# A change to a kernel

A Trainium2 kernel in Tile for eight cores. Each change is traced through the code before it is run; then its result is given, and at the end why.

## The inputs

From the reference program:

~~~python
kernel_name = 'mk_prb_d1_jaxref_r4_5e4d83'
~~~

The reference program's inputs, by name, type and shape, before any split over the cores:

~~~text
L0_attn_x: bfloat16 [2, 1024, 512]
L0_attn_Wq: bfloat16 [512, 512]
L0_attn_Wk: bfloat16 [512, 512]
L0_attn_Wv: bfloat16 [512, 512]
L0_attn_Wg: bfloat16 [512, 512]
L0_attn_Wo: bfloat16 [512, 512]
L0_attn_gamma: bfloat16 [512]
L0_attn_beta: bfloat16 [512]
L0_ffn_up_kernel: bfloat16 [512, 2048]
L0_ffn_up_bias: bfloat16 [2048]
L0_ffn_down_kernel: bfloat16 [2048, 512]
L0_ffn_down_bias: bfloat16 [512]
~~~

## The kernel

This version passes the check below. Parts that the changes do not touch are left out, as marked.

~~~python
import concourse.bass as bass
import concourse.tile as tile
from concourse import mybir
BF = mybir.dt.bfloat16
F32 = mybir.dt.float32
I16 = mybir.dt.int16
A = mybir.AluOpType
ACT = mybir.ActivationFunctionType
X = mybir.AxisListType.X
D = 512
EPS = 1e-5
_CORES8 = ("core_a", "core_b", "hbm")
def input_shard_spec():
    head = (("core_b", "hbm"), None)
    return {
        "L0_attn_Wq": head,
        "L0_attn_Wk": head,
        "L0_attn_Wv": head,
        "L0_attn_Wg": head,
        "L0_ffn_up_kernel": (None, _CORES8),
        "L0_ffn_down_kernel": (_CORES8, None),
    }
def kernel(tc: tile.TileContext, ins: dict, outs: list) -> None:
# ... lines 24 to 26 left out
    V, S, P, T = nc.vector, nc.scalar, nc.gpsimd, nc.tensor
# ... lines 28 to 31 left out
    ):
        def mk(shape, dt, name):
            return sb.tile(shape, dt, name=name)
        wup = mk([128, 8, 1024], BF, "wup")
        wdn = mk([128, 2, 8, 512], BF, "wdn")
        yr = mk([128, 8, 128], BF, "yr")
# ... lines 38 to 42 left out
        ) as cc:
# ... lines 44 to 49 left out
            for nm in ("g", "v", "k", "q"):
                wn[nm] = mk([128, 512], BF, "wn_" + nm)
            def load_w(eng, nm):
                eng.dma_start(out=wn[nm][:], in_=ins["L0_attn_W" + nm][:, :])
            xb = mk([128, 8, 512], BF, "xb")
            def load_x(n0, n1):
                nc.sync.dma_start(
                    out=xb[:, n0:n1, :],
                    in_=x[bass.ds(bidx, 1), 128 * n0:128 * n1, :].rearrange("o (n p) d -> p (o n) d", p=128),
                )
# ... lines 60 to 84 left out
            L = mk([128, 4, 32], BF, "Lmat")
# ... lines 86 to 101 left out
            H = mk([128, 8], BF, "Hmat")
# ... lines 103 to 105 left out
            P.affine_select(out=H[:], in_=H[:], compare_op=A.is_ge, fill=0.0, base=15,
                            pattern=[[16, 8]], channel_multiplier=-1)
            cm = mk([128, 4, 32], I16, "cmask")
            P.memset(cm[:], 1)
            cmask = mk([128, 8, 32], I16, "cmask8")
            for g in range(4):
                P.affine_select(out=cm[32 * g:32 * g + 32, 0, :], in_=cm[32 * g:32 * g + 32, 0, :],
                                compare_op=A.is_ge, fill=0, base=0, pattern=[[1, 32]], channel_multiplier=-1)
            V.tensor_copy(cmask[:], cm[:, 0:1, :].to_broadcast([128, 8, 32]))
            onesm = mk([128, 128], BF, "onesm")
            P.memset(onesm[:], 1.0)
            Asb = []
            for h in range(4):
                a = mk([128, 8, 32], BF, f"A{h}")
                P.memset(a[:], 0.0)
                Asb.append(a)
            nhalf = mk([128, 2], F32, "nhalf")
            P.memset(nhalf[:], -0.5)
            sel = mk([3, 128], BF, "sel")
# ... lines 125 to 129 left out
            dd1 = mk([128, 32, 16], F32, "dd1")
            M0 = mk([128, 32, 17], F32, "M0")
            M1 = mk([128, 32, 4, 4], F32, "M1")
            P.memset(dd0[:, :, 16:17], 0.0)
            P.memset(dd1[:, :, 15:16], 0.0)
            P.memset(M0[:, :, 16:17], 0.0)
            def quant(pq, wt, G, tag):
                am = mk([128, G, 4], F32, tag + "am")
                V.tensor_reduce(out=am[:], in_=pq, axis=X, op=A.max, apply_absolute_value=True)
                yield
                ab = mk([128, G, 4], BF, tag + "ab")
                V.tensor_scalar(out=ab[:], in0=am[:], scalar1=1e-30, scalar2=None, op0=A.max)
                yield
                sc4 = mk([128, G, 4], BF, tag + "sc4")
                V.tensor_scalar(out=sc4[:].bitcast(I16), in0=ab[:].bitcast(I16), scalar1=0x7F80, scalar2=None,
                                op0=A.bitwise_and)
                yield
                inv = mk([128, G, 4], BF, tag + "inv")
                V.tensor_scalar(out=inv[:].bitcast(I16), in0=sc4[:].bitcast(I16), scalar1=-1, scalar2=0x7F00 + 0x100,
                                op0=A.mult, op1=A.add)
                yield
                def over_rows(t):
                    return t[:].unsqueeze(2).to_broadcast([128, G, 32, 4])
                xs = mk([128, G, 32, 4], BF, tag + "xs")
                V.tensor_tensor(out=xs[:], in0=wt, in1=over_rows(inv), op=A.mult)
                yield
                pe = mk([128, G, 32, 4], BF, tag + "pe")
                V.tensor_scalar(out=pe[:].bitcast(I16), in0=xs[:].bitcast(I16), scalar1=0x7F80, scalar2=None,
                                op0=A.bitwise_and)
                yield
                V.tensor_scalar(out=xs[:].bitcast(I16), in0=xs[:].bitcast(I16), scalar1=1, scalar2=None,
                                op0=A.bitwise_or)
                yield
                V.tensor_scalar(out=pe[:], in0=pe[:], scalar1=1.0, scalar2=96.0, op0=A.max, op1=A.mult)
                yield
                V.tensor_tensor(out=xs[:], in0=xs[:], in1=pe[:], op=A.add)
                yield
                V.tensor_tensor(out=xs[:], in0=xs[:], in1=pe[:], op=A.subtract)
                yield
                V.tensor_scalar(out=xs[:], in0=xs[:], scalar1=6.0, scalar2=-6.0, op0=A.min, op1=A.max)
                yield
                sc = mk([128, G, 4], BF, tag + "sc")
                V.tensor_scalar(out=sc[:], in0=sc4[:], scalar1=0.25, scalar2=None, op0=A.mult)
                yield
                qf = mk([128, G, 128], BF, tag + "qf")
                V.tensor_tensor(out=qf[:].rearrange("p g (j b) -> p g j b", j=32), in0=xs[:],
                                in1=over_rows(sc), op=A.mult)
                yield qf
            def steps(g, n):
                for _ in range(n):
                    r = next(g)
                return r
            def evac(eng, out, in_):
                if eng is S:
                    S.copy(out=out, in_=in_)
                else:
                    eng.tensor_copy(out, in_)
# ... lines 187 to 204 left out
            psum = {}
            def w_mean(nm):
                junk = mk([128, 512], BF, "junk" + nm)
                sm = mk([128, 1], F32, "wsum" + nm)
                S.activation(out=junk[:], in_=wn[nm][:], func=ACT.Copy, accum_out=sm[:])
                mean[nm] = mk([128, 1], BF, "wnm" + nm)
                P.tensor_scalar(out=mean[nm][:], in0=sm[:], scalar1=-1.0 / D, scalar2=None, op0=A.mult)
            def w_transpose(nm):
                p_w = pw.tile([128, 4, 128], F32, name="p_w", tag="w")
                for kt in range(4):
                    T.matmul(p_w[:, kt, :], lhsT=wn[nm][:, 128 * kt:128 * kt + 128], rhs=ident[:], start=True, stop=False)
                    T.matmul(p_w[:, kt, :], lhsT=mean[nm][:].to_broadcast([128, 128]), rhs=ident[:], start=False, stop=True)
                psum["w" + nm] = p_w
            def w_evac(nm):
                S.activation(out=wT[:, :, wT_at[nm], :], in_=psum["w" + nm][:], func=ACT.Copy,
                             scale=-1.0 if nm == "g" else 1.0)
            def x_transpose(n):
                p_x = pt.tile([128, 4, 128], BF, name="p_x", tag="tr")
                for kt in range(4):
                    T.transpose(p_x[:, kt, :], xb[:, n, 128 * kt:128 * kt + 128], ident[:])
                psum["x", n] = p_x
            def x_evac(n, eng):
                evac(eng, xT[:, :, 128 * n:128 * n + 128], psum["x", n][:])
            def gram(n0):
                p_gm = pw.tile([128, 2, 129], F32, name="p_gm", tag="w")
                for i in range(2):
                    n = n0 + i
                    for kt in range(4):
                        xs = xT[:, kt, 128 * n:128 * n + 128]
                        T.matmul(p_gm[:, i, 0:128], lhsT=xs, rhs=xs, start=kt == 0, stop=kt == 3)
                    for kt in range(4):
                        xs = xT[:, kt, 128 * n:128 * n + 128]
                        T.matmul(p_gm[:, i, 128:129], lhsT=xs, rhs=onesm[:, 0:1], start=kt == 0, stop=kt == 3)
                psum["gm", n0] = p_gm
            def gram_read(n0):
                p_gm = psum["gm", n0]
                for i in range(2):
                    n = n0 + i
                    dj = mk([128, 128], F32, f"dj{n}")
                    V.scalar_tensor_tensor(out=dj[:], in0=p_gm[:, i, 0:128], scalar=1.0 / D, in1=ident[:],
                                           op0=A.mult, op1=A.mult, accum_out=ss[:, n:n + 1])
                V.tensor_copy(sx[:, n0:n0 + 2], p_gm[:, :, 128])
            def halves(hf):
                return slice(512 * hf, 512 * hf + 512), slice(4 * hf, 4 * hf + 4)
            def rstd(hf):
                _, n4 = halves(hf)
                V.scalar_tensor_tensor(out=m2[:, n4], in0=sx[:, n4], scalar=1.0 / (D * D), in1=sx[:, n4],
                                       op0=A.mult, op1=A.mult)
                V.scalar_tensor_tensor(out=ss[:, n4], in0=ss[:, n4], scalar=EPS, in1=m2[:, n4], op0=A.add,
                                       op1=A.subtract)
                lv = mk([128, 4], F32, f"lv{hf}")
                S.activation(out=lv[:], in_=ss[:, n4], func=ACT.Ln)
                S.activation(out=rs[:, n4], in_=lv[:], func=ACT.Exp, scale=-0.5)
                V.scalar_tensor_tensor(out=rs2[:, n4], in0=rs[:, n4], scalar=32.0 ** -0.5, in1=rs[:, n4],
                                       op0=A.mult, op1=A.mult)
            def vg(n):
                p_vg = pm.tile([128, 256], F32, name="p_vg", tag="mm")
                for kt in range(4):
                    T.matmul(p_vg[:], lhsT=xT[:, kt, 128 * n:128 * n + 128],
                             rhs=wT[:, kt, 2:4, :].rearrange("p a b -> p (a b)"), start=kt == 0, stop=kt == 3)
                psum["vg", n] = p_vg
            def vg_read(n, eng):
                p_vg = psum["vg", n]
                S.activation(out=ez[:, n, :], in_=p_vg[:, 128:256], func=ACT.Exp, scale=rs[:, n:n + 1])
                if eng is S:
                    S.activation(out=vt[:, n, :], in_=p_vg[:, 0:128], func=ACT.Copy, scale=rs2[:, n:n + 1])
                else:
                    eng.tensor_scalar(out=vt[:, n, :], in0=p_vg[:, 0:128], scalar1=rs2[:, n:n + 1], scalar2=None,
                                      op0=A.mult)
            def gate(hf):
                _, n4 = halves(hf)
                V.tensor_scalar(out=ez[:, n4, :], in0=ez[:, n4, :], scalar1=1e18, scalar2=None, op0=A.min)
                S.activation(out=gt[:, n4, :], in_=ez[:, n4, :], func=ACT.Ln, bias=1.0)
            def decay(hf):
                p_b = pm.tile([128, 512], F32, name="p_b", tag="mm")
                for i in range(4):
                    T.matmul(p_b[:, 128 * i:128 * i + 128], lhsT=gt[:, 4 * hf + i, :],
                             rhs=L[:].rearrange("p a b -> p (a b)"), start=True, stop=True)
                p_h = pm.tile([128, 4, 8], F32, name="p_h", tag="mm")
                for i in range(4):
                    T.matmul(p_h[:, i, :], lhsT=gt[:, 4 * hf + i, :], rhs=H[:], start=True, stop=True)
                psum["b", hf] = p_b
                psum["h", hf] = p_h
            def decay_read(hf):
                sl, _ = halves(hf)
                S.activation(out=en[:, sl], in_=psum["b", hf][:], func=ACT.Exp, scale=1.0)
                S.activation(out=ep[:, sl], in_=psum["b", hf][:], func=ACT.Exp, scale=-1.0)
                V.tensor_copy(hs[:, 32 * hf:32 * hf + 32], psum["h", hf][:].rearrange("p a b -> p (a b)"))
            def qk(nm, hf):
                sl, _ = halves(hf)
                p_qk = pw.tile([128, 512], F32, name="p_qk", tag="w")
                for kt in range(4):
                    T.matmul(p_qk[:], lhsT=wT[:, kt, wT_at[nm], :], rhs=xT[:, kt, sl], start=kt == 0, stop=kt == 3)
                psum[nm, hf] = p_qk
            def qk_read(nm, hf):
                sl, _ = halves(hf)
                dst, e = (k1, en) if nm == "k" else (q1, ep)
                V.scalar_tensor_tensor(out=dst[:, sl], in0=e[:, sl], scalar=1e30, in1=psum[nm, hf][:],
                                       op0=A.min, op1=A.mult)
            def k_transpose(hf):
                p_kt = pt.tile([128, 4, 128], BF, name="p_kt", tag="tr")
                for i in range(4):
                    n = 4 * hf + i
                    T.transpose(p_kt[:, i, :], k1[:, 128 * n:128 * n + 128], ident[:])
                psum["kt", hf] = p_kt
            def k_evac(hf):
                _, n4 = halves(hf)
                S.copy(out=kt_[:, n4, :], in_=psum["kt", hf][:])
# ... lines 313 to 315 left out
            xnT = mk([128, 4, 256], BF, "xnT")
            def own_stats():
                for t in range(2):
                    st = mk([128, 6], F32, f"sto{t}")
                    V.bn_stats(out=st[:], in_=xo[:, t, :])
                    V.bn_aggr(out=mvo[:, t, :], in_=st[:])
                veo = mk([128, 2], F32, "veo")
                V.tensor_scalar(out=veo[:], in0=mvo[:, :, 1], scalar1=EPS, scalar2=None, op0=A.add)
                P.tensor_tensor(out=rso[:], in0=veo[:], in1=nhalf[:], op=A.pow)
                P.tensor_tensor(out=r2[:], in0=rso[:], in1=rso[:], op=A.mult)
            xn = [mk([128, 4, 32, 4], BF, f"xn{t}") for t in range(2)]
            def own_norm(t):
                V.tensor_scalar(out=xn[t][:], in0=xo[:, t, :].rearrange("p (k b j) -> p k j b", j=32, b=4),
                                scalar1=mvo[:, t, 0:1], scalar2=rso[:, t:t + 1], op0=A.subtract, op1=A.mult)
            def own_transpose(t):
                p_x = pt.tile([128, 4, 128], BF, name="p_xn", tag="tr")
                for i in range(4):
                    T.transpose(p_x[:, i, :], xn[t][:, i].rearrange("p a b -> p (a b)"), ident[:])
                psum["xn", t] = p_x
            def own_evac(t, eng):
                evac(eng, xnT[:, :, 128 * t:128 * t + 128], psum["xn", t][:])
            ub = mk([128, 16], F32, "ub")
# ... lines 338 to 342 left out
            def vectors():
                V.tensor_copy(ubp[:], ubr[:].rearrange("p (h b j) -> p h j b", j=32, b=4))
                p_g = pt.tile([128, 24], BF, name="p_g", tag="tr")
                for fh in range(2):
                    T.transpose(p_g[:, 8 * fh:8 * fh + 8], ubp[:, fh].rearrange("p a b -> p (a b)"), ident[0:8, 0:8])
                T.transpose(p_g[:, 16:24], gbr[:], ident[0:8, 0:8])
                V.tensor_copy(ub[:], p_g[:, 0:16])
                V.tensor_copy(gf[:], p_g[:, 16:20])
                V.tensor_copy(gb[:].rearrange("p c t -> p t c"), p_g[:, 16:24].rearrange("p (t c) -> p t c", t=2))
            def wo_transpose(ot):
                p_w = pt.tile([128, 4, 128], BF, name="p_wo", tag="tr")
                for ct in range(4):
                    T.transpose(p_w[:, ct, :], wo_n[:, ot, 128 * ct:128 * ct + 128], ident[:])
                psum["wo", ot] = p_w
            def wo_evac(ot, eng):
                evac(eng, woT[:, :, 128 * ot:128 * ot + 128], psum["wo", ot][:])
            def wo_gamma():
                for ct in range(4):
                    V.tensor_scalar(out=wgT[:, ct, :], in0=woT[:, ct, :], scalar1=gf[:, ct:ct + 1], scalar2=None,
                                    op0=A.mult)
            def wo_rows():
                p_c = pm.tile([2, 512], F32, name="p_c", tag="mm")
                for ct in range(4):
                    T.matmul(p_c[:], lhsT=gb[:, ct, :], rhs=woT[:, ct, :], start=ct == 0, stop=ct == 3)
                V.tensor_copy(cb[0:2, :], p_c[:])
            hT = mk([128, 16, 256], BF, "hT")
            def up(ft):
                r, fh = ft // 2, ft % 2
                p_u = pm.tile([128, 256], F32, name="p_u", tag="mm")
                for i in range(4):
                    o = i * 256 + fh * 128
                    T.matmul(p_u[:], lhsT=wup[:, r, o:o + 128], rhs=xnT[:, i, :], start=i == 0, stop=i == 3)
                S.activation(out=hT[:, ft, :], in_=p_u[:], func=ACT.Gelu_apprx_tanh,
                             bias=ub[:, 8 * fh + r:8 * fh + r + 1])
            with tc.manual_schedule(engines={mybir.EngineType.PE, mybir.EngineType.DVE, mybir.EngineType.Activation}):
                with tc.psum_pool(name="pw", bufs=2) as pw, tc.psum_pool(name="pq", bufs=2) as pq:
                    wt_up = mk([128, 8, 32, 4], BF, "wt_up")
                    p_up = pq.tile([128, 8, 128], BF, name="p_up", tag="q")
                    up_src = p_up[:].rearrange("p g (b j) -> p g b j", j=32)
                    for nh in range(2):
                        for kt in range(4):
                            T.transpose(p_up[:, 4 * nh + kt, :], up_n[:, kt, 128 * nh:128 * nh + 128], ident[:])
                        g4 = slice(4 * nh, 4 * nh + 4)
                        S.copy(out=wt_up[:, g4].rearrange("p g j b -> p g b j"), in_=up_src[:, g4])
                    qu = quant(up_src, wt_up[:], 8, "u")
                    w_mean("g")
                    w_mean("v")
                    x_transpose(0)
                    x_transpose(1)
                    steps(qu, 4)
                    x_evac(0, V)
                    x_evac(1, S)
                    w_transpose("g")
                    w_transpose("v")
                    w_evac("g")
                    w_mean("k")
                    w_evac("v")
                    w_mean("q")
                    steps(qu, 2)
                    x_transpose(2)
                    x_transpose(3)
                    x_evac(2, V)
                    x_evac(3, S)
                    steps(qu, 2)
                    w_transpose("k")
                    w_evac("k")
                    gram(0)
                    x_transpose(4)
                    x_transpose(5)
                    w_transpose("q")
                    steps(qu, 2)
                    x_evac(4, V)
                    x_evac(5, S)
                    w_evac("q")
                    steps(qu, 2)
                    gram_read(0)
                    gram(2)
                    x_transpose(6)
                    x_transpose(7)
                    x_evac(6, V)
                    x_evac(7, S)
                    u_qf = steps(qu, 1)
                    gram_read(2)
                    rstd(0)
                    vg(0)
                    vg(1)
                    pb_up = pq.tile([128, 4, 256], BF, name="pb_up", tag="q")
                    for kt in range(4):
                        for nh in range(2):
                            T.transpose(pb_up[:, kt, 128 * nh:128 * nh + 128], u_qf[:, 4 * nh + kt, :], ident[:])
                    upq = mk([128, 4, 2, 32, 4], BF, "upq")
                    pbv = pb_up[:].rearrange("p i (h b j) -> p i h j b", j=32, h=2)
                    for i in range(4):
                        evac(V if i % 2 else S, upq[:, i], pbv[:, i])
                    inc_u = cc.remote_dma_broadcast_einops(
                        wup[:], upq[:].rearrange("p i h j b -> p (i h j b)"), remote_sem=cc.sems[0],
                        repeat="R p c -> S p R c")
                    cc.wait_inc(cc.sems[0], inc_u, acquire=[wup[:]])
                    gram(4)
                    gram(6)
                    wt_dn = mk([128, 8, 32, 4], BF, "wt_dn")
                    p_dn = pq.tile([128, 8, 128], BF, name="p_dn", tag="q")
                    dn_src = p_dn[:].rearrange("p g (b j) -> p g b j", j=32)
                    for dq in range(4):
                        for fh in range(2):
                            T.transpose(p_dn[:, 2 * dq + fh, :], dn_n[:, fh, 128 * dq:128 * dq + 128], ident[:])
                    qd = [quant(dn_src[:, 4 * ch:4 * ch + 4], wt_dn[:, 4 * ch:4 * ch + 4], 4, f"d{ch}") for ch in range(2)]
                    for n in range(2):
                        vg_read(n, V)
                    gram_read(4)
                    gram_read(6)
                    rstd(1)
                    qk("k", 0)
                    vg(2)
                    vg(3)
                    for n in range(2, 4):
                        vg_read(n, V)
                    qk("q", 0)
                    gate(0)
                    steps(qd[0], 4)
                    decay(0)
                    decay_read(0)
                    own_stats()
                    vg(4)
                    vg(5)
                    vg_read(4, S)
                    vg_read(5, S)
                    qk_read("k", 0)
                    for ch in range(2):
                        S.copy(out=wt_dn[:, 4 * ch:4 * ch + 4].rearrange("p g j b -> p g b j"),
                               in_=dn_src[:, 4 * ch:4 * ch + 4])
                    qk_read("q", 0)
                    vg(6)
                    vg(7)
                    k_transpose(0)
                    vg_read(6, V)
                    vg_read(7, V)
                    k_evac(0)
                    gate(1)
                    own_norm(0)
                    own_norm(1)
                    steps(qd[1], 4)
                    decay(1)
                    decay_read(1)
                    qk("k", 1)
                    qk("q", 1)
                    dd = mk([128, 32], F32, "dd")
                    hv = hs[:].rearrange("p (c t) -> p c t", t=2)
                    ds = mk([128, 31], F32, "dsum")
                    V.tensor_tensor(out=ds[:], in0=hv[:, 0:31, 1], in1=hv[:, 1:32, 0], op=A.add)
                    S.activation(out=dd[:, 0:31], in_=ds[:], func=ACT.Exp, scale=-1.0)
                    P.tensor_copy(dd0[:, :, 0:16], dd[:, 0:16].unsqueeze(1).to_broadcast([128, 32, 16]))
                    P.tensor_copy(dd1[:, :, 0:15], dd[:, 16:31].unsqueeze(1).to_broadcast([128, 32, 15]))
                    qk_read("k", 1)
                    qk_read("q", 1)
                    own_transpose(0)
                    own_transpose(1)
                    own_evac(0, S)
                    own_evac(1, V)
                    k_transpose(1)
                    k_evac(1)
                    vectors()
                with tc.psum_pool(name="pg", bufs=1) as pg:
                    GL = pg.tile([128, 4, 2, 8, 32], F32, name="GL")
                    for c in range(32):
                        n, s = c // 4, c % 4
                        for h in range(4):
                            hp = slice(32 * h, 32 * h + 32)
                            cs = slice(32 * c, 32 * c + 32)
                            T.matmul(GL[32 * s:32 * s + 32, h, 0, n, :], lhsT=k1[hp, cs], rhs=q1[hp, cs],
                                     start=True, stop=True)
                    for c in range(32):
                        n, s = c // 4, c % 4
                        sp = slice(32 * s, 32 * s + 32)
                        for h in range(4):
                            hp = slice(32 * h, 32 * h + 32)
                            T.matmul(GL[hp, s, 1, n, :], lhsT=kt_[sp, n, hp], rhs=vt[sp, n, hp], start=True, stop=True)
                    for q in range(4):
                        o0 = M0[:, :, 0:16].rearrange("p v (n s) -> p v n s", s=4)[:, :, :, q].rearrange("p v n -> p n v")
                        evac(V if q % 2 else S, o0, GL[:, q, 1, 0:4])
                    for q in range(4):
                        evac(V if q % 2 else S, M1[:, :, :, q].rearrange("p v n -> p n v"), GL[:, q, 1, 4:8])
                    for h in range(4):
                        V.copy_predicated(Asb[h][:], cmask[:], GL[:, h, 0])
                    up(0)
                    up(1)
                    T0 = mk([128, 32, 17], BF, "T0")
                    T1 = mk([128, 32, 16], BF, "T1")
                    V.tensor_tensor_scan(out=T0[:].rearrange("p a b -> p (a b)"),
                                         data0=M0[:].rearrange("p a b -> p (a b)"),
                                         data1=dd0[:].rearrange("p a b -> p (a b)"), initial=0.0, op0=A.add, op1=A.mult)
                    V.tensor_tensor(out=M1[:, :, 0, 0], in0=M1[:, :, 0, 0], in1=T0[:, :, 15], op=A.add)
                    V.tensor_tensor_scan(out=T1[:].rearrange("p a b -> p (a b)"),
                                         data0=M1[:].rearrange("p a b c -> p (a b c)"),
                                         data1=dd1[:].rearrange("p a b -> p (a b)"), initial=0.0, op0=A.add, op1=A.mult)
                    for c in range(32):
                        n, s = c // 4, c % 4
                        sp = slice(32 * s, 32 * s + 32)
                        for h in range(4):
                            hp = slice(32 * h, 32 * h + 32)
                            T.matmul(GL[hp, s, 0, n, :], lhsT=vt[sp, n, hp], rhs=Asb[h][sp, n, :], start=n == 0, stop=False)
                    p_k = pt.tile([1, 1], F32, name="p_k", tag="tr")
                    tc.keep_in_program_order(
                        T.matmul(p_k[:], lhsT=onesm[:, 0:1], rhs=onesm[:, 0:1], start=True, stop=True))
                    mark = mk([1, 1], F32, "mark")
                    marked = S.copy(out=mark[:], in_=p_k[:])
                    up(2)
                    up(3)
                    for c in range(1, 32):
                        n, s = c // 4, c % 4
                        cs = slice(32 * c, 32 * c + 32)
                        for h in range(4):
                            hp = slice(32 * h, 32 * h + 32)
                            m = T.matmul(GL[hp, s, 0, n, :],
                                         lhsT=T0[hp, :, c - 1] if c < 17 else T1[hp, :, c - 17],
                                         rhs=q1[hp, cs], start=False, stop=n == 7)
                            if c <= 4:
                                tc.add_manual_dep(m.ins, marked.ins.name, mybir.DependencyInfo(
                                    mybir.DependencyClass.Sync, mybir.DependencyReason.DATA),
                                    reason="row tiles of one bank in turn")
                    steps(qd[0], 8)
                    d_qf = [steps(qd[0], 1), None]
                    y = mk([128, 8, 4, 32], BF, "y")
                    for s in range(4):
                        evac(V if s % 2 else S, y[:, :, s, :], GL[:, s, 0])
                inc_y = cc.remote_dma_broadcast_einops(yr[:], y[:].rearrange("p n s t -> p (n s t)"),
                                                       remote_sem=cc.sems[3], rearrange="R p (S t) -> S p R t")
                cc.wait_inc(cc.sems[3], inc_y, acquire=[yr[:]])
                with tc.psum_pool(name="po", bufs=1) as po:
                    dnq = [mk([128, 512], BF, f"dnq{ch}") for ch in range(2)]
                    inc_d = [None, None]
                    def dn_send(ch):
                        pb = pt.tile([128, 2, 256], BF, name="pb_dn", tag="tr")
                        for fh in range(2):
                            for dq in range(2):
                                T.transpose(pb[:, fh, 128 * dq:128 * dq + 128], d_qf[ch][:, 2 * dq + fh, :], ident[:])
                        S.copy(out=dnq[ch][:], in_=pb[:].rearrange("p a b -> p (a b)"))
                        inc_d[ch] = cc.remote_dma_broadcast_einops(wdn[:, ch], dnq[ch][:], remote_sem=cc.sems[1 + ch],
                                                                   repeat="R p c -> S p R c")
                    dn_send(0)
# ... lines 583 to 596 left out
                    p_m = pt.tile([1, 256], F32, name="p_m", tag="tr")
                    p_s = pt.tile([128, 2, 2], F32, name="p_s", tag="tr")
# ... lines 599 to 620 left out
                    for t in range(2):
                        p_o = po.tile([128, 512], F32, name=f"p_o{t}")
# ... lines 623 to 628 left out
                    p_d = [po.tile([128, 512], F32, name=f"p_d{t}") for t in range(2)]
                    for ch in range(2):
                        cc.wait_inc(cc.sems[1 + ch], inc_d[ch], acquire=[wdn[:, ch]])
                        cs = slice(256 * ch, 256 * ch + 256)
                        for t in range(2):
# ... lines 634 to 641 left out
                            inc_o = cc.remote_dma_broadcast_einops(gath[:, :, t, cs], res[:, t, cs],
                                                                   remote_sem=cc.sems[4 + k], repeat="R p c -> S p R c")
                            cc.wait_inc(cc.sems[4 + k], inc_o, acquire=[gath[:, :, t, cs]])
                            nc.sync.dma_start(out=out[t, :, cs].rearrange("(r p) d -> p r d", p=128),
                                              in_=gath[:, :, t, cs])
~~~

## The check

Each version is built for the chip and then run in the instruction-level simulator with its race detector on. The run must end, and the outputs must be finite and agree with the reference within bounds. A version can fail by a data race, a semaphore race, a deadlock, NaN or inf, wrong values, a read of memory that it has not written, or a refusal by the build. The simulator fills memory that was never written with NaN and refuses most reads of bytes that still belong to an earlier tile. Tile gives a tile its slot at its first write; tiles of one tag take their slots in the order in which the code first writes them, while other ready work may be reordered; a deadlock over slots is found when the kernel is built.

## Change 1, to the kernel above

~~~diff
--- before.py
+++ after.py
@@ -114,11 +114,8 @@
             V.tensor_copy(cmask[:], cm[:, 0:1, :].to_broadcast([128, 8, 32]))
             onesm = mk([128, 128], BF, "onesm")
             P.memset(onesm[:], 1.0)
-            Asb = []
-            for h in range(4):
-                a = mk([128, 8, 32], BF, f"A{h}")
-                P.memset(a[:], 0.0)
-                Asb.append(a)
+            Asb = mk([128, 4, 8, 32], BF, "Asb")
+            P.memset(Asb[:], 0.0)
             nhalf = mk([128, 2], F32, "nhalf")
             P.memset(nhalf[:], -0.5)
             sel = mk([3, 128], BF, "sel")
@@ -135,8 +132,10 @@
             P.memset(M0[:, :, 16:17], 0.0)
             def quant(pq, wt, G, tag):
                 am = mk([128, G, 4], F32, tag + "am")
-                V.tensor_reduce(out=am[:], in_=pq, axis=X, op=A.max, apply_absolute_value=True)
-                yield
+                g = G // len(pq)
+                for k, part in enumerate(pq):
+                    V.tensor_reduce(out=am[:, g * k:g * k + g], in_=part, axis=X, op=A.max, apply_absolute_value=True)
+                    yield
                 ab = mk([128, G, 4], BF, tag + "ab")
                 V.tensor_scalar(out=ab[:], in0=am[:], scalar1=1e-30, scalar2=None, op0=A.max)
                 yield
@@ -228,22 +227,20 @@
             def gram(n0):
                 p_gm = pw.tile([128, 2, 129], F32, name="p_gm", tag="w")
                 for i in range(2):
-                    n = n0 + i
                     for kt in range(4):
-                        xs = xT[:, kt, 128 * n:128 * n + 128]
+                        xs = xT[:, kt, 128 * (n0 + i):128 * (n0 + i) + 128]
                         T.matmul(p_gm[:, i, 0:128], lhsT=xs, rhs=xs, start=kt == 0, stop=kt == 3)
                     for kt in range(4):
-                        xs = xT[:, kt, 128 * n:128 * n + 128]
+                        xs = xT[:, kt, 128 * (n0 + i):128 * (n0 + i) + 128]
                         T.matmul(p_gm[:, i, 128:129], lhsT=xs, rhs=onesm[:, 0:1], start=kt == 0, stop=kt == 3)
                 psum["gm", n0] = p_gm
             def gram_read(n0):
-                p_gm = psum["gm", n0]
                 for i in range(2):
                     n = n0 + i
                     dj = mk([128, 128], F32, f"dj{n}")
-                    V.scalar_tensor_tensor(out=dj[:], in0=p_gm[:, i, 0:128], scalar=1.0 / D, in1=ident[:],
+                    V.scalar_tensor_tensor(out=dj[:], in0=psum["gm", n0][:, i, 0:128], scalar=1.0 / D, in1=ident[:],
                                            op0=A.mult, op1=A.mult, accum_out=ss[:, n:n + 1])
-                V.tensor_copy(sx[:, n0:n0 + 2], p_gm[:, :, 128])
+                V.tensor_copy(sx[:, n0:n0 + 2], psum["gm", n0][:, :, 128])
             def halves(hf):
                 return slice(512 * hf, 512 * hf + 512), slice(4 * hf, 4 * hf + 4)
             def rstd(hf):
@@ -257,23 +254,28 @@
                 S.activation(out=rs[:, n4], in_=lv[:], func=ACT.Exp, scale=-0.5)
                 V.scalar_tensor_tensor(out=rs2[:, n4], in0=rs[:, n4], scalar=32.0 ** -0.5, in1=rs[:, n4],
                                        op0=A.mult, op1=A.mult)
-            def vg(n):
-                p_vg = pm.tile([128, 256], F32, name="p_vg", tag="mm")
-                for kt in range(4):
-                    T.matmul(p_vg[:], lhsT=xT[:, kt, 128 * n:128 * n + 128],
-                             rhs=wT[:, kt, 2:4, :].rearrange("p a b -> p (a b)"), start=kt == 0, stop=kt == 3)
-                psum["vg", n] = p_vg
-            def vg_read(n, eng):
-                p_vg = psum["vg", n]
-                S.activation(out=ez[:, n, :], in_=p_vg[:, 128:256], func=ACT.Exp, scale=rs[:, n:n + 1])
-                if eng is S:
-                    S.activation(out=vt[:, n, :], in_=p_vg[:, 0:128], func=ACT.Copy, scale=rs2[:, n:n + 1])
-                else:
-                    eng.tensor_scalar(out=vt[:, n, :], in0=p_vg[:, 0:128], scalar1=rs2[:, n:n + 1], scalar2=None,
-                                      op0=A.mult)
+            def vg(n0):
+                p_vg = pm.tile([128, 2, 256], F32, name="p_vg", tag="mm")
+                for i in range(2):
+                    n = n0 + i
+                    for kt in range(4):
+                        T.matmul(p_vg[:, i, :], lhsT=xT[:, kt, 128 * n:128 * n + 128],
+                                 rhs=wT[:, kt, 2:4, :].rearrange("p a b -> p (a b)"), start=kt == 0, stop=kt == 3)
+                psum["vg", n0] = p_vg
+            def vg_read(n0):
+                p_vg = psum["vg", n0]
+                for i in range(2):
+                    n = n0 + i
+                    S.activation(out=ez[:, n, :], in_=p_vg[:, i, 128:256], func=ACT.Exp, scale=rs[:, n:n + 1])
+                for i in range(2):
+                    n = n0 + i
+                    V.tensor_scalar(out=vt[:, n, :], in0=p_vg[:, i, 0:128], scalar1=rs2[:, n:n + 1], scalar2=None,
+                                    op0=A.mult)
+            def gate_clamp(hf):
+                _, n4 = halves(hf)
+                V.tensor_scalar(out=ez[:, n4, :], in0=ez[:, n4, :], scalar1=1e18, scalar2=None, op0=A.min)
             def gate(hf):
                 _, n4 = halves(hf)
-                V.tensor_scalar(out=ez[:, n4, :], in0=ez[:, n4, :], scalar1=1e18, scalar2=None, op0=A.min)
                 S.activation(out=gt[:, n4, :], in_=ez[:, n4, :], func=ACT.Ln, bias=1.0)
             def decay(hf):
                 p_b = pm.tile([128, 512], F32, name="p_b", tag="mm")
@@ -292,7 +294,7 @@
                 V.tensor_copy(hs[:, 32 * hf:32 * hf + 32], psum["h", hf][:].rearrange("p a b -> p (a b)"))
             def qk(nm, hf):
                 sl, _ = halves(hf)
-                p_qk = pw.tile([128, 512], F32, name="p_qk", tag="w")
+                p_qk = (pq if hf else pw).tile([128, 512], F32, name="p_qk", tag="q" if hf else "w")
                 for kt in range(4):
                     T.matmul(p_qk[:], lhsT=wT[:, kt, wT_at[nm], :], rhs=xT[:, kt, sl], start=kt == 0, stop=kt == 3)
                 psum[nm, hf] = p_qk
@@ -374,118 +376,121 @@
                     T.matmul(p_u[:], lhsT=wup[:, r, o:o + 128], rhs=xnT[:, i, :], start=i == 0, stop=i == 3)
                 S.activation(out=hT[:, ft, :], in_=p_u[:], func=ACT.Gelu_apprx_tanh,
                              bias=ub[:, 8 * fh + r:8 * fh + r + 1])
+            warm = mk([128, 512], BF, "warm")
             with tc.manual_schedule(engines={mybir.EngineType.PE, mybir.EngineType.DVE, mybir.EngineType.Activation}):
                 with tc.psum_pool(name="pw", bufs=2) as pw, tc.psum_pool(name="pq", bufs=2) as pq:
+                    p_dummy = pm.tile([128, 512], F32, name="p_dummy", tag="mm")
+                    def spin(n):
+                        for _ in range(n):
+                            T.matmul(p_dummy[:], lhsT=warm[:, 0:128], rhs=warm[:], start=True, stop=True)
+                    V.memset(warm[:], 0.0)
+                    spin(6)
                     wt_up = mk([128, 8, 32, 4], BF, "wt_up")
-                    p_up = pq.tile([128, 8, 128], BF, name="p_up", tag="q")
-                    up_src = p_up[:].rearrange("p g (b j) -> p g b j", j=32)
+                    up_src = []
                     for nh in range(2):
+                        p_up = pq.tile([128, 4, 128], BF, name="p_up", tag="q")
                         for kt in range(4):
-                            T.transpose(p_up[:, 4 * nh + kt, :], up_n[:, kt, 128 * nh:128 * nh + 128], ident[:])
-                        g4 = slice(4 * nh, 4 * nh + 4)
-                        S.copy(out=wt_up[:, g4].rearrange("p g j b -> p g b j"), in_=up_src[:, g4])
+                            T.transpose(p_up[:, kt, :], up_n[:, kt, 128 * nh:128 * nh + 128], ident[:])
+                        up_src.append(p_up[:].rearrange("p g (b j) -> p g b j", j=32))
+                    w_mean("g")
+                    for nh in (1, 0):
+                        S.copy(out=wt_up[:, 4 * nh:4 * nh + 4].rearrange("p g j b -> p g b j"), in_=up_src[nh])
                     qu = quant(up_src, wt_up[:], 8, "u")
-                    w_mean("g")
+                    spin(2)
                     w_mean("v")
                     x_transpose(0)
                     x_transpose(1)
-                    steps(qu, 4)
+                    steps(qu, 5)
+                    w_transpose("g")
+                    x_evac(1, S)
+                    steps(qu, 2)
                     x_evac(0, V)
-                    x_evac(1, S)
-                    w_transpose("g")
                     w_transpose("v")
                     w_evac("g")
                     w_mean("k")
                     w_evac("v")
-                    w_mean("q")
                     steps(qu, 2)
                     x_transpose(2)
                     x_transpose(3)
+                    x_evac(3, S)
+                    w_mean("q")
                     x_evac(2, V)
-                    x_evac(3, S)
+                    gram(0)
+                    w_transpose("k")
                     steps(qu, 2)
-                    w_transpose("k")
-                    w_evac("k")
-                    gram(0)
                     x_transpose(4)
                     x_transpose(5)
+                    x_evac(5, S)
+                    w_evac("k")
+                    x_evac(4, V)
+                    gram_read(0)
+                    gram(2)
                     w_transpose("q")
-                    steps(qu, 2)
-                    x_evac(4, V)
-                    x_evac(5, S)
+                    x_transpose(6)
+                    x_transpose(7)
+                    x_evac(7, S)
                     w_evac("q")
                     steps(qu, 2)
-                    gram_read(0)
-                    gram(2)
-                    x_transpose(6)
-                    x_transpose(7)
+                    u_qf = steps(qu, 1)
                     x_evac(6, V)
-                    x_evac(7, S)
-                    u_qf = steps(qu, 1)
                     gram_read(2)
                     rstd(0)
+                    gram(4)
+                    gram(6)
                     vg(0)
-                    vg(1)
-                    pb_up = pq.tile([128, 4, 256], BF, name="pb_up", tag="q")
-                    for kt in range(4):
-                        for nh in range(2):
-                            T.transpose(pb_up[:, kt, 128 * nh:128 * nh + 128], u_qf[:, 4 * nh + kt, :], ident[:])
+                    vg(2)
+                    pb_up = []
+                    for i in range(2):
+                        pb = pq.tile([128, 2, 256], BF, name="pb_up", tag="q")
+                        for k in range(2):
+                            for nh in range(2):
+                                T.transpose(pb[:, k, 128 * nh:128 * nh + 128], u_qf[:, 4 * nh + 2 * i + k, :], ident[:])
+                        pb_up.append(pb)
                     upq = mk([128, 4, 2, 32, 4], BF, "upq")
-                    pbv = pb_up[:].rearrange("p i (h b j) -> p i h j b", j=32, h=2)
-                    for i in range(4):
-                        evac(V if i % 2 else S, upq[:, i], pbv[:, i])
+                    for i, eng in ((0, S), (1, V)):
+                        for k in range(2):
+                            evac(eng, upq[:, 2 * i + k].rearrange("p h j b -> p h b j"),
+                                 pb_up[i][:, k].rearrange("p (h b j) -> p h b j", j=32, h=2))
                     inc_u = cc.remote_dma_broadcast_einops(
                         wup[:], upq[:].rearrange("p i h j b -> p (i h j b)"), remote_sem=cc.sems[0],
                         repeat="R p c -> S p R c")
                     cc.wait_inc(cc.sems[0], inc_u, acquire=[wup[:]])
-                    gram(4)
-                    gram(6)
+                    gram_read(4)
+                    gram_read(6)
+                    rstd(1)
                     wt_dn = mk([128, 8, 32, 4], BF, "wt_dn")
                     p_dn = pq.tile([128, 8, 128], BF, name="p_dn", tag="q")
                     dn_src = p_dn[:].rearrange("p g (b j) -> p g b j", j=32)
                     for dq in range(4):
                         for fh in range(2):
                             T.transpose(p_dn[:, 2 * dq + fh, :], dn_n[:, fh, 128 * dq:128 * dq + 128], ident[:])
-                    qd = [quant(dn_src[:, 4 * ch:4 * ch + 4], wt_dn[:, 4 * ch:4 * ch + 4], 4, f"d{ch}") for ch in range(2)]
-                    for n in range(2):
-                        vg_read(n, V)
-                    gram_read(4)
-                    gram_read(6)
-                    rstd(1)
+                    qd = [quant([dn_src[:, 4 * ch:4 * ch + 4]], wt_dn[:, 4 * ch:4 * ch + 4], 4, f"d{ch}")
+                          for ch in range(2)]
                     qk("k", 0)
-                    vg(2)
-                    vg(3)
-                    for n in range(2, 4):
-                        vg_read(n, V)
                     qk("q", 0)
+                    vg_read(0)
+                    vg_read(2)
+                    own_stats()
+                    gate_clamp(0)
+                    vg(4)
+                    vg(6)
+                    vg_read(4)
                     gate(0)
+                    vg_read(6)
+                    gate_clamp(1)
+                    gate(1)
+                    decay(0)
                     steps(qd[0], 4)
-                    decay(0)
                     decay_read(0)
-                    own_stats()
-                    vg(4)
-                    vg(5)
-                    vg_read(4, S)
-                    vg_read(5, S)
-                    qk_read("k", 0)
                     for ch in range(2):
                         S.copy(out=wt_dn[:, 4 * ch:4 * ch + 4].rearrange("p g j b -> p g b j"),
                                in_=dn_src[:, 4 * ch:4 * ch + 4])
+                    qk_read("k", 0)
                     qk_read("q", 0)
-                    vg(6)
-                    vg(7)
+                    qk("k", 1)
                     k_transpose(0)
-                    vg_read(6, V)
-                    vg_read(7, V)
-                    k_evac(0)
-                    gate(1)
-                    own_norm(0)
-                    own_norm(1)
-                    steps(qd[1], 4)
                     decay(1)
                     decay_read(1)
-                    qk("k", 1)
-                    qk("q", 1)
                     dd = mk([128, 32], F32, "dd")
                     hv = hs[:].rearrange("p (c t) -> p c t", t=2)
                     ds = mk([128, 31], F32, "dsum")
@@ -493,14 +498,19 @@
                     S.activation(out=dd[:, 0:31], in_=ds[:], func=ACT.Exp, scale=-1.0)
                     P.tensor_copy(dd0[:, :, 0:16], dd[:, 0:16].unsqueeze(1).to_broadcast([128, 32, 16]))
                     P.tensor_copy(dd1[:, :, 0:15], dd[:, 16:31].unsqueeze(1).to_broadcast([128, 32, 15]))
+                    steps(qd[1], 4)
+                    qk("q", 1)
+                    k_evac(0)
                     qk_read("k", 1)
                     qk_read("q", 1)
+                    k_transpose(1)
+                    k_evac(1)
+                    own_norm(0)
+                    own_norm(1)
                     own_transpose(0)
                     own_transpose(1)
                     own_evac(0, S)
                     own_evac(1, V)
-                    k_transpose(1)
-                    k_evac(1)
                     vectors()
                 with tc.psum_pool(name="pg", bufs=1) as pg:
                     GL = pg.tile([128, 4, 2, 8, 32], F32, name="GL")
@@ -517,13 +527,8 @@
                         for h in range(4):
                             hp = slice(32 * h, 32 * h + 32)
                             T.matmul(GL[hp, s, 1, n, :], lhsT=kt_[sp, n, hp], rhs=vt[sp, n, hp], start=True, stop=True)
-                    for q in range(4):
-                        o0 = M0[:, :, 0:16].rearrange("p v (n s) -> p v n s", s=4)[:, :, :, q].rearrange("p v n -> p n v")
-                        evac(V if q % 2 else S, o0, GL[:, q, 1, 0:4])
-                    for q in range(4):
-                        evac(V if q % 2 else S, M1[:, :, :, q].rearrange("p v n -> p n v"), GL[:, q, 1, 4:8])
-                    for h in range(4):
-                        V.copy_predicated(Asb[h][:], cmask[:], GL[:, h, 0])
+                    S.copy(out=M0[:, :, 0:16].rearrange("p v (n s) -> p s n v", s=4), in_=GL[:, :, 1, 0:4])
+                    S.copy(out=M1[:].rearrange("p v n s -> p s n v"), in_=GL[:, :, 1, 4:8])
                     up(0)
                     up(1)
                     T0 = mk([128, 32, 17], BF, "T0")
@@ -531,6 +536,7 @@
                     V.tensor_tensor_scan(out=T0[:].rearrange("p a b -> p (a b)"),
                                          data0=M0[:].rearrange("p a b -> p (a b)"),
                                          data1=dd0[:].rearrange("p a b -> p (a b)"), initial=0.0, op0=A.add, op1=A.mult)
+                    V.copy_predicated(Asb[:], cmask[:].unsqueeze(1).to_broadcast([128, 4, 8, 32]), GL[:, :, 0])
                     V.tensor_tensor(out=M1[:, :, 0, 0], in0=M1[:, :, 0, 0], in1=T0[:, :, 15], op=A.add)
                     V.tensor_tensor_scan(out=T1[:].rearrange("p a b -> p (a b)"),
                                          data0=M1[:].rearrange("p a b c -> p (a b c)"),
@@ -540,7 +546,7 @@
                         sp = slice(32 * s, 32 * s + 32)
                         for h in range(4):
                             hp = slice(32 * h, 32 * h + 32)
-                            T.matmul(GL[hp, s, 0, n, :], lhsT=vt[sp, n, hp], rhs=Asb[h][sp, n, :], start=n == 0, stop=False)
+                            T.matmul(GL[hp, s, 0, n, :], lhsT=vt[sp, n, hp], rhs=Asb[sp, h, n, :], start=n == 0, stop=False)
                     p_k = pt.tile([1, 1], F32, name="p_k", tag="tr")
                     tc.keep_in_program_order(
                         T.matmul(p_k[:], lhsT=onesm[:, 0:1], rhs=onesm[:, 0:1], start=True, stop=True))
@@ -562,11 +568,14 @@
                                     reason="row tiles of one bank in turn")
                     steps(qd[0], 8)
                     d_qf = [steps(qd[0], 1), None]
-                    y = mk([128, 8, 4, 32], BF, "y")
-                    for s in range(4):
-                        evac(V if s % 2 else S, y[:, :, s, :], GL[:, s, 0])
-                inc_y = cc.remote_dma_broadcast_einops(yr[:], y[:].rearrange("p n s t -> p (n s t)"),
-                                                       remote_sem=cc.sems[3], rearrange="R p (S t) -> S p R t")
+                    y = [mk([128, 8, 2, 32], BF, f"y{i}") for i in range(2)]
+                    for i, eng in ((0, S), (1, V)):
+                        evac(eng, y[i][:].rearrange("p n s t -> p s n t"), GL[:, 2 * i:2 * i + 2, 0])
+                inc_y = 0
+                for i in range(2):
+                    inc_y += cc.remote_dma_broadcast_einops(
+                        yr[:, :, 64 * i:64 * i + 64], y[i][:].rearrange("p n s t -> p (n s t)"),
+                        remote_sem=cc.sems[3], rearrange="R p (S t) -> S p R t")
                 cc.wait_inc(cc.sems[3], inc_y, acquire=[yr[:]])
                 with tc.psum_pool(name="po", bufs=1) as po:
                     dnq = [mk([128, 512], BF, f"dnq{ch}") for ch in range(2)]
~~~

### Trace

1. Hunks in order.
   - `Asb`: four tiles become one `[128, 4, 8, 32]` BF tile.
   - `quant`: takes a list of sources and gains one yield per source.
   - `gram`, `gram_read`: names only.
   - `vg`, `vg_read`: take pairs, tile `[128, 2, 256]` F32, tag "mm". `gate` is split into `gate_clamp` and `gate`.
   - `qk`: half 1 moves to pool `pq`, tag "q".
   - Manual schedule: adds `warm`, `p_dummy` and `spin`, splits `p_up` and `pb_up` in two, and reorders the rest.
   - `GL` evacuation: two ScalarE copies and one `copy_predicated` after the first scan.
   - `y`: two tiles and two sends on `cc.sems[3]`.

2. `quant` count. The body has 13 yields with one source and 14 with two. The calls for `qu` are 5+2+2+2+2+1 = 14, so `u_qf = steps(qu, 1)` receives `qf`. For `qd[0]` they are 4+8+1 = 13. With `g = 8 // 2 = 4`, the slices of `am` are 0:4 and 4:8, each `[128,4,4]` from `[128,4,4,32]` reduced over j. For `qd` the list has one member and `g = 4`. All of `am` is written before `ab` reads it, and `wt_up` is copied by ScalarE before step 6 (`xs`) uses it. The counts agree.

3. `warm` and `p_dummy`. `V.memset(warm[:], 0.0)` precedes `spin(6)`. The output of 512 fp32 is one bank, and every matmul has `start=True`. Nothing reads `p_dummy`. Could it hold a slot for ever? Its last accessor is `spin(2)`. Since `decay` writes `p_b` and `p_h` before either is read, "mm" has at least two slots; `vg(0)` takes one and `vg(2)` the other after `spin(2)`. No later access holds it.

4. Tag "mm" afterwards. `vg(4)` needs `vg(0)`'s slot and `vg(6)` needs `vg(2)`'s; `vg_read(0)` and `vg_read(2)` stand before both. `decay(0)` writes `p_b` and `p_h` after `vg_read(4)` and `vg_read(6)`; `decay(1)` follows `decay_read(0)`. Every release is earlier in program order, so the ordered engines cannot form a cycle here.

5. Tag "w", two slots. The sequence is g, v, gram0, k, gram2, q, gram4, gram6, qk k0, qk q0. Each needs the tile two places before to be read:
   - gram0 after `w_evac("g")`, k after `w_evac("v")`;
   - gram2 after `gram_read(0)`, q after `w_evac("k")`;
   - gram4 after `gram_read(2)`, gram6 after `w_evac("q")`;
   - the two qk tiles after `gram_read(4)` and `gram_read(6)`.

   Each reader stands earlier in the text.

6. Tag "q", two slots. The sequence is p_up0, p_up1, pb_up0, pb_up1, p_dn, qk k1, qk q1. The readers of `p_up` are the two copies and the two reduces, done long before `pb_up`. `p_dn` follows the evacuations of `pb_up`, and qk k1 takes the other slot. Does qk q1 meet a live `p_dn`? Its readers are both `wt_dn` copies, the reduce in `steps(qd[0], 4)` and the reduce in `steps(qd[1], 4)`. The last of these is printed directly before `qk("q", 1)`; with the old place of that call the cycle would have been real, but here it closes.

7. Tag "tr": the pairs x0/x1, x2/x3, x4/x5 and x6/x7 are each evacuated before the next pair. Then come kt0, kt1, xn0, xn1 and p_g. `k_evac(0)` and `k_evac(1)` precede both `own_transpose` calls, and `own_evac` precedes `vectors()`.

8. Moved reads. `gram(0)` reads chunks 0 and 1 after both evacuations; `gram(2)`, `gram(4)` and `gram(6)` likewise, the last after `x_evac(7, S)` and `x_evac(6, V)`. `w_mean("q")` precedes `w_transpose("q")`. `rstd(1)` runs after `gram_read(6)` and before `vg_read(4)`. `gate_clamp(0)` follows `vg_read(2)`, which fills chunks 2 and 3, and `gate_clamp(1)` follows `vg_read(6)`. `qk_read("k", 1)` follows `decay_read(1)`, and `ds` reads `hs` after both halves. No read comes before its write.

9. `vg` accumulation. In the bank, i=0 runs four matmuls to `stop`, then i=1 starts with columns 256:512. By the Trainium skill's PSUM page, a first matmul clears bits over the whole bank on the quadrants it writes, not data. Group 0 is already finished, so its sums stand. ScalarE and VectorE both read the bank; Tile orders same-bank accesses of two engines within one tile.

10. `pb_up` indices. For i=1, k=0, nh=1 the source is `u_qf[:, 6, :]`, which is the old `4*nh + kt` with kt=2. The destination `upq[:, 2]` viewed as (h b j) matches `pb_up[1][:, 0]` of 256 columns. The same values land at the same places.

11. `GL` evacuation. `GL[:, :, 1, 0:4]` is `[128, 4 s, 4 n, 32 v]`; the output steps are s 1, n 4, v 17 in `M0`, and s 1, n 4, v 16 in `M1`. For s=3, n=3 that is column 15, as before. Is a read over four banks legal? The Trainium skill's page of advanced engine details says a single instruction may read multiple PSUM banks. Three free dims already occur in the `wt_up` copy. Column 16 of `M0` keeps its memset.

12. `copy_predicated`. Output and data are `[128, 4, 8, 32]`, and the mask is `[128, 8, 32]` broadcast at step 0 over h. The last two dims merge, leaving at most two free dims per operand. The only PSUM input is `GL`, and mask and output are in SBUF. `Asb` is memset by GpSimd in full, so the unselected half is zero. Moving it after the scan: does the PE overwrite `GL[..., 0, ...]` too soon? The matmul with `rhs=Asb[sp, h, n, :]` needs that write of `Asb`, hence comes after the read. `vt[sp]` and `Asb[sp]` start at the same partition.

13. Row tiles. The first three loops put row tile b only into bank b; the `marked` dependency still stands between the third and fourth. The copies read whole banks, and Tile orders them against PE writes.

14. `y`. For i=1, s=3 the old column inside a rank was 96+t; now it is 64 + 32 + t in `yr`. The dims of 8 × 64 match `yr[:, :, 64:128]`. Each ends in `cc.sems[3]`. Can the wait pass early? `inc_y` is the sum of both returns and there is one wait, after both sends, so no smaller set of increments meets it. The sum needs the return to be a number; that function is not printed, and the passing code only hands it to `wait_inc`.

15. Space: `warm` adds 1 KiB per partition; `Asb` and `y` keep their totals. The full total cannot be formed from the printed lines.

16. Weighing: no fault was found. The riskiest new access is qk q1 in `p_dn`'s slot, closed by `steps(qd[1], 4)` before it. Next is the doubled use of `cc.sems[3]`, closed by the summed wait. The forecast is a pass, with small doubt over the unseen helper and the broadcast mask.

Verdict before the run: it passes the check (chance of passing: 82 in 100).

### Result

The version passed the check.

## Why change 1 passed

A near version deadlocked:

~~~text
concourse.bass_interp.DeadlockException: Deadlock detected!
Tile p_w_384 (needed by I-385, InstMatmult from kernel.py::214) is waiting for a slot of tag 'w' of pool 'pw' (bufs=2); all of that tag's slots are held by p_gm_326, p_gm_367.
If the tiles on a line above must be live at the same time, raise bufs= for their tag or give some of them another tag.
Core 0, ins I-386, InstMatmult from kernel.py::215 deadlocked waiting for instruction I-385, InstMatmult from kernel.py::214 to start in instruction I-386
Core 0, ins I-387, InstMatmult from kernel.py::214 deadlocked waiting for instruction I-386, InstMatmult from kernel.py::215 to start in instruction I-387
[cut]
~~~

From that version to this one:

~~~diff
--- before.py
+++ after.py
@@ -424,4 +424,5 @@
                     w_evac("k")
                     x_evac(4, V)
+                    gram_read(0)
                     gram(2)
                     w_transpose("q")
@@ -433,5 +434,4 @@
                     u_qf = steps(qu, 1)
                     x_evac(6, V)
-                    gram_read(0)
                     gram_read(2)
                     rstd(0)
~~~

Tag "w" of pool `pw` has two slots (`bufs=2`, message), and the tile that lacks a slot in the near version is `p_w` of `w_transpose("q")`. In the passing version `gram_read(0)` stands before `gram(2)`. So the slot of `gram(0)` and the slot freed by `w_evac("k")` both have their readers earlier in the code, and `gram(2)` and `w_transpose("q")` each find one.

The near version moves `gram_read(0)` to just after `x_evac(6, V)`. `gram(2)` then takes the slot freed by `w_evac("k")`, and `p_w_384` finds its tag held by `p_gm_326` and `p_gm_367`, which by order are the tiles of `gram(0)` and `gram(2)`. Under `tc.manual_schedule` PE and DVE keep code order. PE stops at the waiting matmul, so `x_transpose(6)` behind it never runs. `x_evac(6, V)` needs that transpose, and `gram_read(0)`, which would free a slot, stands behind it on DVE. The message names the slot wait; the rest of the cycle follows from the code.

The rule, from code and message: under `tc.manual_schedule`, where no other slot of the tag comes free, a slot's releasing read must not depend on PE work that stands behind the write waiting for that slot.

On a chip. No chip run of this version is shown, and a pass in the simulator leaves that open.

The trace in hindsight. The forecast was right. Step 5 decided it, by placing `gram_read(0)` before `gram(2)`.

Step 5 is false in "Each needs the tile two places before to be read" and "gram2 after `gram_read(0)`": the message shows `p_gm_367` holding a slot while `p_gm_326` was still unread, so `gram(2)` took the slot freed by `w_evac("k")`, and q was the tile lacking a slot.

Step 6 is false in "the cycle would have been real": at the old place, after `decay_read(1)`, the DVE work up to `steps(qd[1], 4)` needs only PE work already issued (not run).

The pass settles the doubts on the sum `inc_y` and the broadcast mask in the simulator. Step 13 is false in "The copies read whole banks": each of the two ScalarE copies of `GL` into `M0` and `M1` reads 128 of the 512 columns of each bank. Steps 3 and 7 rested on unprinted bufs of "mm" and "tr"; the reason in step 3 does not suffice, since with one slot `p_h` could follow `p_b` once ScalarE had read it (not run).

To carry over. When tiles of a two-slot PSUM tag and their reads are reordered under a manual schedule, check for each new tile that some slot's last reader does not sit, on its own engine, behind work that needs PE instructions after the waiting write.
